# A change to a kernel

A Trainium2 kernel in raw Bass. Each change is traced through the code before it is run; then its result is given, and at the end why.

## The inputs

From the reference program:

~~~python
kernel_name = 'mk_gnn_preln_d4_gnn_r8_87c4cf'
~~~

The reference program's inputs, by name, type and shape:

~~~text
x: float32 [6250, 128]
src: int32 [206250]
dst: int32 [206250]
edge_attr_128: float32 [206250, 128]
edge_attr_2: float32 [206250, 2]
edge_weight: float32 [206250]
L1_gnn_mW1: float32 [258, 128]
L1_gnn_mb1: float32 [128]
L1_gnn_mW2: float32 [128, 128]
L1_gnn_mb2: float32 [128]
L1_gnn_uW1: float32 [256, 128]
L1_gnn_ub1: float32 [128]
L1_gnn_uW2: float32 [128, 128]
L1_gnn_ub2: float32 [128]
L1_gnn_gamma: float32 [128]
L1_gnn_beta: float32 [128]
L2_gnn_weight: float32 [128, 128]
L2_gnn_bias: float32 [128]
L3_gnn_W1: float32 [3, 128, 128]
L3_gnn_b1: float32 [3, 128]
L3_gnn_g1: float32 [3, 128]
L3_gnn_be1: float32 [3, 128]
L3_gnn_W2: float32 [3, 128, 128]
L3_gnn_b2: float32 [3, 128]
L3_gnn_g2: float32 [3, 128]
L3_gnn_be2: float32 [3, 128]
~~~

## The kernel

This version passes the check below. Parts that the changes do not touch are left out, as marked.

~~~python
from contextlib import ExitStack
import concourse.bass as bass
from concourse import mybir
FP32 = mybir.dt.float32
I32 = mybir.dt.int32
ALU = mybir.AluOpType
ACT = mybir.ActivationFunctionType
ENG = mybir.EngineType
NODES = 6250
EDGES = 206250
F = 128
P = 128
BLOCKS = -(-NODES // P)
# ... lines 14 to 17 left out
SG = -(-STEPS // P)
# ... lines 19 to 30 left out
LAYERS = 3
CHUNK = 4
CHUNKS = BLOCKS // CHUNK
C1 = CHUNKS + 1
WN = 2
WCOLS = WN * BLOCKS
# ... lines 37 to 43 left out
NP = BLOCKS * P
# ... lines 45 to 47 left out
def build_gnn(nc, x, src, dst, weight, attr128, attr2T, mW1, mb1, mW2, mb2, uW1, ub1, uW2, ub2, gamma, beta,
              W2g, bias2g, L3W1T, L3b1, L3g1, L3be1, L3W2T, L3b2, L3g2, L3be2, out):
    ctx = ExitStack()
    with ctx:
        def sb(name, shape, dt=FP32):
            return ctx.enter_context(nc.sbuf_tensor(name, shape, dt))
        def sem(name):
            return ctx.enter_context(nc.semaphore(name))
# ... lines 56 to 67 left out
        H = sb("H", [P, BLOCKS, F])
        ACC = sb("ACC", [P, BLOCKS, 2 * F + 1])
        T1 = sb("T1", [P, BLOCKS, F])
        BIG = sb("BIG", [P, 2 * NP])
        HT = BIG[:, 0:NP]
# ... lines 73 to 93 left out
        WR = ACCf[:, WG * (P + RUN):WG * (2 * P + RUN)]
        LOF = BIG[:, 0:WG * P]
        CODEF = BIG[:, WG * P:2 * WG * P]
# ... lines 97 to 100 left out
        OA = BIG[:, NP:NP + RING * QW * P].rearrange("p (s c) -> p s c", c=P)
        OR = T1f[:, WINDOWS:WINDOWS + RING * QW * 2 * WCOLS].rearrange("p (s c) -> p s c", c=2 * WCOLS)
        assert WINDOWS + RING * QW * 2 * WCOLS <= NP and NP + RING * QW * P <= 2 * NP - WINDOWS
        WB = [ACCf[:, k * NP:(k + 1) * NP] for k in range(2)]
        CB = [HT.bitcast(BF16)[:, k * NP:(k + 1) * NP] for k in range(2)]
# ... lines 106 to 111 stand in the diff
        ones = sb("ones", [P, P])
        epsc = sb("epsc", [P, 1])
        mW1s = sb("mW1s", [P, 2 * F])
# ... lines 115 to 119 left out
        lw1 = sb("lw1", [P, F])
        lw2 = sb("lw2", [P, F])
        bc = {}
# ... lines 123 to 125 left out
        g1c = sb("g1c", [P, 1])
        be1c = sb("be1c", [P, 1])
        b1r = sb("b1r", [1, F])
        b2r = sb("b2r", [1, F])
# ... lines 130 to 151 left out
        ST = sb("ST", [P, BLOCKS, 6])
        MV = sb("MV", [P, BLOCKS, 2])
        rstd = sb("rstd", [P, BLOCKS])
# ... lines 155 to 163 left out
        PS = [ctx.enter_context(nc.psum_tensor(f"ps{k}", [P, 512], FP32)) for k in range(8)]
        waits_passed = sem("waits_passed")
        fill_ready, consts, ident_zero = sem("fill_ready"), sem("consts"), sem("ident_zero")
        x_in, weights_in, layer_in = sem("x_in"), sem("weights_in"), sem("layer_weights_in")
# ... lines 168 to 175 left out
        pass_done = sem("pass_done")
# ... lines 177 to 180 left out
        hT_ps, hT_sb = sem("hT_in_psum"), sem("hT_in_sbuf")
        p_ps, p_sb, q_sb = sem("pq_in_psum"), sem("p_in_sbuf"), sem("q_in_sbuf")
        s_ready, sT_ps, sT_sb = sem("mean_hidden_ready"), sem("mean_hiddenT_in_psum"), sem("mean_hiddenT_in_sbuf")
# ... lines 184 to 192 stand in the diff
        wcode_ready, wturned, wcopied = sem("window_rows_ready"), sem("window_rows_turned"), sem("window_table_copied")
        over_ready, over_ps, flag_ready, flag_out = sem("overfull_ready"), sem("overfull_in_psum"), sem("flag_ready"), sem("flag_stored")
        hot_ready, hotw_ready = sem("window_onehots_ready"), sem("window_weighted_ready")
        group_ps, group_out = sem("group_in_psum"), sem("group_copied")
# ... lines 197 to 203 stand in the diff
        parts_ready = sem("h_parts_ready")
        general_sum, general_slots, general_hot, general_staged, general_init = (
            sem("general_sum_ready"), sem("general_slots_free"), sem("general_onehot_ready"), sem("general_indices_staged"), sem("general_pad"))
        general_out = sem("general_table_stored")
# ... lines 208 to 214 stand in the diff
                body(i * 2 + 1, CHUNK, 1)
            body(CHUNKS, 1, 0)
        def chunks_of_pe(body):
            for c in range(C1):
                body(c, CHUNK if c < CHUNKS else 1, c % 2)
        def pipeline(eng, lag, values, position):
# ... lines 221 to 223 left out
            with eng.Fori(1, BODIES) as i:
# ... lines 225 to 231 left out
        def wait_alone(eng, signal, value):
            eng.wait_ge(signal, value)
            eng.sem_inc(waits_passed, 1)
        def node_store(eng, dram, array, signal):
            eng.dma_start(dram[0:(BLOCKS - 1) * P, :].rearrange("(b p) f -> p b f", p=P),
                          array[:, 0:BLOCKS - 1, :]).then_inc(signal, 16)
            eng.dma_start(dram[(BLOCKS - 1) * P:NODES, :], array[0:LAST, BLOCKS - 1, :]).then_inc(signal, 16)
        def registers(engine, row, i, top, lag=0, n=U):
            _, values = nc.values_load_multi_w_load_instructions(
# ... lines 241 to 243 left out
        def blk(array, c, nb):
            return array[:, bass.ds(c * CHUNK, nb), :]
        def cols(array, c, nb):
            return array[:, bass.ds(c * CHUNK * P, nb * P)]
        def bank(pair, par, nb):
            return PS[pair + par][:, 0:nb * P]
        def bank3(pair, par, nb):
            return bank(pair, par, nb).rearrange("p (b f) -> p b f", f=F)
        def block_pairs(eng, body):
            with eng.Fori(0, BLOCKS // 2) as i:
# ... lines 254 to 259 stand in the diff
        def two_ways(eng, overfull, dense, general):
            with eng.If(overfull == 0):
                dense()
            with eng.Else():
                general()
# ... lines 265 to 270 left out
        def _(sp):
# ... lines 272 to 315 left out
            overfull = flag_of(ENG.SP, sp)
# ... lines 317 to 320 left out
            block_pairs(sp, store_block)
            sp.wait_ge(mat_out[0], 32 * 25)
            sp.wait_ge(mat_out[1], 32 * 24)
            def load_weights(base):
                def body(b, par, i):
                    sp.wait_ge(wsum_ps, base * BLOCKS + b + 1)
                    sp.dma_start(WIN[par], weight_mat[b, :, :]).then_inc(wblk_in[par], 16)
# ... lines 328 to 337 stand in the diff
            sp.wait_ge(h_ready, C1)
            two_ways(sp, overfull, lambda: load_weights(0), lambda: general_table(H, h_ready, C1))
            sp.wait_ge(p_sb, C1 + 1)
# ... lines 341 to 343 left out
            with sp.Fori(0, BODIES) as i:
                first = registers(ENG.SP, start_row, i, EDGES - P)
                for u in range(U):
                    k = u % SLOTS
                    sp.wait_ge(slots_free, i * U + (u + 1))
                    sp.dma_start(HE[:, k, F:2 * F], attr128[bass.ds(first[u], P), :]).then_inc(attr_in[k], 16)
                    sp.dma_start(A2[:, k, :], attr2T[:, bass.ds(first[u], P)]).then_inc(attr_in[k], 16)
            sp.wait_ge(sup_sb, C1 + 1)
# ... lines 352 to 358 stand in the diff
                               (bc["be2"][:, :], L3be2[bass.ds(l, 1), :].broadcast_to([P, F])),
                               (g1c[:, :], L3g1[bass.ds(l * F, F), :]), (be1c[:, :], L3be1[bass.ds(l * F, F), :])):
# ... lines 361 to 367 stand in the diff
        @block.gpsimd
        def _(pool):
            pool.memset(fill[:, :], FAR).then_inc(fill_ready, 1)
            pool.iota(iotai[:, :], pattern=[[1, P]], base=0, channel_multiplier=0).then_inc(fill_ready, 1)
            pool.memset(ones[:, :], 1.0).then_inc(fill_ready, 1)
            pool.iota(sveci[:, :], pattern=[[P, SG]], base=0, channel_multiplier=1).then_inc(consts, 1)
            pool.memset(ident[:, :], 0.0).then_inc(ident_zero, 1)
            pool.wait_ge(ident_zero, 1)
            pool.affine_select(out=ident[:, :], in_=ident[:, :], compare_op=ALU.not_equal, fill=1.0, base=0,
                               pattern=[[-1, P]], channel_multiplier=1).then_inc(consts, 1)
            pool.memset(epsc[:, :], EPS).then_inc(consts, 1)
            pool.memset(SRC[:, TROWS:TROWS + U], 0).then_inc(consts, 1)
            pool.iota(w2i[:, :], pattern=[[WN * P, WG]], base=0, channel_multiplier=WN).then_inc(consts, 1)
# ... lines 381 to 387 left out
            for g in range(WG):
                pool.indirect_dma_start(TD[:, g * P:(g + 1) * P], None, dst_rows, bass.IndirectOffsetOnAxis(ap=twi[:, g:g + 1], axis=0)).then_inc(td_in, 16)
            pool.wait_ge(wstart_ready, 1)
            for g in range(WG):
                for rows, to, n in ((src_rows, SR, P), (dst_rows, DR, RUN), (w_rows, WR, P)):
                    pool.indirect_dma_start(to[:, g * n:(g + 1) * n], None, rows.rearrange("t (c a) -> (t c) a", a=1),
                                            bass.IndirectOffsetOnAxis(ap=wstart[:, g:g + 1], axis=0)).then_inc(wrows_in, 16)
            pool.sem_inc(slots_free, SLOTS)
            pool.sem_inc(general_slots, SLOTS)
            pool.wait_ge(wcopied, WCOPIES)
            def weighted(b, par, i):
                pool.tensor_copy(WS[:, par, :], WW[:, bass.ds(b * WPB, WPB)]).then_inc(ws_ready, 1)
# ... lines 400 to 423 left out
            def general(at):
                wait_alone(pool, general_out, (at + 1) * 32)
                gathers(tables[0], at, general_staged, general_slots, general_gathered)
            nothing = lambda: pool.sem_inc(waits_passed, 1)
            overfull = flag_of(ENG.Pool, pool)
# ... lines 429 to 435 left out
        def _(act):
            for s in copied:
                if s not in (q_sb, agg_sb, o_sb, sup_sb):
                    act.sem_inc(s, 1)
            def stds(n):
                act.wait_ge(aggr_done, n * 6)
                act.activation(rstd[:, :], MV[:, :, 1], ACT.Sqrt, bias=epsc[:, 0:1]).then_inc(std_ready, 1)
            def relu_norm(n):
                act.wait_ge(norm_ready, n)
                def body(c, nb, par):
                    for j in range(nb):
                        b = c * CHUNK + j
                        last = act.activation(H[:, b, :], X[:, b, :], ACT.Relu, bias=nmr[:, bass.ds(b, 1)], scale=rstd[:, bass.ds(b, 1)])
                    last.then_inc(h_ready, 1)
                chunks(act, body)
            def copy_out(ready, done, to, pair, func=ACT.Copy, base=0, as_blocks=False, **kw):
                def body(c, nb, par):
                    act.wait_ge(ready, base + c + 1)
                    if as_blocks:
                        act.activation(blk(to, c, nb), bank3(pair, par, nb), func, **kw).then_inc(done, 1)
                    else:
                        act.activation(cols(to, c, nb), bank(pair, par, nb), func, **kw).then_inc(done, 1)
                chunks(act, body)
            act.wait_ge(consts, 5)
            stds(1)
            relu_norm(1)
            for k in range(3 * SG):
                act.wait_ge(turned, k + 1)
                act.activation((SRC, REL, WT)[k % 3][:, k // 3 * P:(k // 3 + 1) * P], PS[k % 4][:, 0:P], ACT.Copy).then_inc(turn_copied, 1)
            for k in range(WCOPIES):
                which, n = k % 3, min(4 * P, WINDOWS - k // 3 * 4 * P)
                act.wait_ge(wturned, k + 1)
# ... lines 468 to 474 stand in the diff
                    act.wait_ge(group_ps, b * GROUPS + q + 1 + RING)
                    for pair, to in ((q % 4, CB[par]), (4 + q % 4, WB[par])):
                        last = act.activation(
                            to.rearrange("p (h d) -> p h d", d=P)[:, :, q * QW * WN:(q + 1) * QW * WN].rearrange("p h (w j) -> p h w j", j=WN),
                            PS[pair][:, 0:QW * WCOLS].rearrange("p (w h j) -> p h w j", w=QW, j=WN), ACT.Copy)
                    last.then_inc(group_out, 1)
            act.wait_ge(flag_out, 16)
            block_pairs(act, group_copies)
            stds(2)
            relu_norm(2)
            copy_out(hT_ps, hT_sb, HT, 0)
            copy_out(p_ps, p_sb, T2n, 2, as_blocks=True)
            act.wait_ge(table_out, 32)
            overfull = flag_of(ENG.Activation, act)
            def act_step(i, u, _, on):
                if on(LAG_T):
                    v = (u - LAG_T) % U
                    act.wait_ge(dt_ps, i * U + (u - LAG_T + 1))
                    act.activation(DT[:, v % 2, :], PS[v % 2][:, 0:P], ACT.Copy).then_inc(dt_sb, 1)
# ... lines 494 to 500 left out
            copy_out(u_ps, u_sb, T2, 6, func=ACT.Relu, bias=ub1c[:, 0:1])
            stds(3)
            stds(4)
            relu_norm(4)
            copy_out(hT_ps, hT_sb, HT, 0, base=C1)
            stds(5)
            relu_norm(5)
            def parts(l):
                def first(c, nb, par):
                    act.activation(HP[:, bass.ds(c * CHUNK, nb), 0, :], blk(H, c, nb), ACT.Copy).then_inc(part1, 1)
                def second(c, nb, par):
# ... lines 512 to 533 stand in the diff
            pe.wait_ge(fill_ready, 3)
            for g in range(SG):
                pe.wait_ge(cmp_ready, g + 1)
                mm = pe.matmul(PS[7][:, 0:BLOCKS - 1], ones[:, :], cmp[:, g, :], start=(g == 0), stop=(g == SG - 1))
            mm.then_inc(tau_ready, 1)
            for k in range(3 * SG):
# ... lines 540 to 542 left out
                pe.transpose(PS[k % 4][:, 0:P], (SRCF, RELF, RW)[k % 3][:, k // 3, :], ident[:, :]).then_inc(turned, 1)
            for k in range(WCOPIES):
# ... lines 545 to 548 left out
                for g in range(k // 3 * 4, min(k // 3 * 4 + 4, WG)):
                    mm = pe.transpose(PS[k % 4][:, g % 4 * P:(g % 4 + 1) * P], (LOF, CODEF, WR)[k % 3][:, g * P:(g + 1) * P], ident[:, :])
                mm.then_inc(wturned, 1)
            pe.wait_ge(over_ready, 2)
            pe.matmul(PS[7][0:1, 0:WG], ones[:, 0:1], over[:, :], start=True, stop=True).then_inc(over_ps, 1)
            pe.wait_ge(flag_out, 16)
            pe.wait_ge(wcopied, WCOPIES)
            pe.sem_inc(group_ps, RING)
            def windows(b, par, i):
                for q in range(GROUPS):
# ... lines 559 to 561 left out
                    for j in range(QW):
                        k = q % RING * QW + j
                        pe.matmul(PS[q % 4][:, j * WCOLS:(j + 1) * WCOLS], OA[:, k, :], OR[:, k, 0:WCOLS], start=True, stop=True)
                        mm = pe.matmul(PS[4 + q % 4][:, j * WCOLS:(j + 1) * WCOLS], OA[:, k, :], OR[:, k, WCOLS:2 * WCOLS], start=True, stop=True)
                    mm.then_inc(group_ps, 1)
            block_pairs(pe, windows)
            pe.wait_ge(group_out, BLOCKS * GROUPS + 4)
            overfull = flag_of(ENG.PE, pe)
            def weight_products(base, array):
                def body(b, par, i):
                    pe.wait_ge(wblk_in[par], (i + 1) * 16 + base * 16 * (BLOCKS // 2 + 1 - par))
                    pe.wait_ge(wsum_used, base * BLOCKS + b + 1)
                    for h in range(BLOCKS):
# ... lines 575 to 590 stand in the diff
                        pe.wait_ge(general_gathered[u % SLOTS], (at * BODIES + i) * 32 + 16 * (u // SLOTS + 1))
                        pe.wait_ge(general_hot, at * STEPS + (i * U + u + 1))
                        pe.matmul(PS[4 + u % 4][:, 0:F], D[:, u % 4, :], G[:, u % SLOTS, :], start=True, stop=True).then_inc(general_sum, 1)
            def turn(ready, offset, ps, sb_, array, pair, base=0):
                def body(c, nb, par):
                    pe.wait_ge(ready, c + offset)
                    pe.wait_ge(sb_, base + c)
                    for j in range(nb):
                        mm = pe.transpose(PS[pair + par][:, j * P:(j + 1) * P], array[:, c * CHUNK + j, :], ident[:, :])
                    mm.then_inc(ps, 1)
                chunks_of_pe(body)
            def times(ready, offset, ps, sb_, arrayT, weights, pair, base=0, bias=None):
                def body(c, nb, par):
                    pe.wait_ge(ready, c + offset)
                    pe.wait_ge(sb_, base + c)
                    for j in range(nb):
                        to = PS[pair + par][:, j * P:(j + 1) * P]
                        if bias is not None:
                            pe.matmul(to, ones[0:1, :], bias, start=True, stop=False)
                        mm = pe.matmul(to, arrayT[:, bass.ds((c * CHUNK + j) * P, P)], weights, start=bias is None, stop=True)
                    mm.then_inc(ps, 1)
# ... lines 612 to 618 stand in the diff
            def pq(c, nb, par):
                pe.wait_ge(hT_sb, c + 2)
                pe.wait_ge(p_sb, c)
                pe.wait_ge(q_sb, c)
                for j in range(nb):
                    lhs = HT[:, bass.ds((c * CHUNK + j) * P, P)]
                    pe.matmul(PS[2 + par][:, j * P:(j + 1) * P], lhs, mW1s[:, 0:F], start=True, stop=True)
                    mm = pe.matmul(PS[4 + par][:, j * P:(j + 1) * P], lhs, mW1s[:, F:2 * F], start=True, stop=True)
                mm.then_inc(p_ps, 1)
            chunks_of_pe(pq)
            pe.wait_ge(regs_in, 96)
            pe.wait_ge(q_sb, C1 + 1)
            def pe_step(i, u, b, on):
                if on(LAG_T):
                    v = (u - LAG_T) % U
                    pe.wait_ge(onehot_ready, i * U + (u - LAG_T + 1))
                    pe.transpose(PS[v % 2][:, 0:P], D[:, v % DSLOTS, :], ident[:, :]).then_inc(dt_ps, 1)
                if on(LAG_PRE):
# ... lines 637 to 642 left out
                    pe.matmul(PS[2 + v % 2][:, 0:F], A2[:, v % SLOTS, :], mWcs[:, :], start=False, stop=True).then_inc(pre_ps, 1)
                if on(LAG_SUM):
                    v = (u - LAG_SUM) % U
                    pe.wait_ge(relu_done, i * U + (u - LAG_SUM + 1))
                    pe.matmul(PS[4 + v % 4][:, 0:2 * F + 1], D[:, v % DSLOTS, :], HE[:, v % SLOTS, :], start=True, stop=True).then_inc(sum_ready, 1)
# ... lines 648 to 650 left out
            turn(agg_sb, 2, aT_ps, aT_sb, ACC[:, :, 0:F], 4)
            def update(c, nb, par):
                pe.wait_ge(aT_sb, c + 2)
                pe.wait_ge(u_sb, c)
                pe.matmul(bank(6, par, nb), uW1s[:, 0, :], cols(HT, c, nb), start=True, stop=False)
                pe.matmul(bank(6, par, nb), uW1s[:, 1, :], cols(T2, c, nb), start=False, stop=True).then_inc(u_ps, 1)
            chunks_of_pe(update)
            times(u_sb, 2, o_ps, o_sb, T2, uW2s[:, :], 0)
            turn(h_ready, 2 * C1 + 1, hT_ps, hT_sb, H, 0, base=C1)
            times(hT_sb, C1 + 2, sup_ps, sup_sb, HT, Wgs[:, :], 2)
# ... lines 661 to 672 stand in the diff
            def link(ins):
                ins.then_inc(link_done, 1)
                links[0] += 1
                dve.wait_ge(link_done, links[0])
            for s in (q_sb, agg_sb, o_sb, sup_sb):
                dve.sem_inc(s, 1)
            def per_block(body):
                with dve.Fori(0, BLOCKS // 7) as i:
                    for j in range(7):
                        body(i * 7 + j)
            def statistics(array, n, wait=None):
                if wait is None:
                    per_block(lambda b: dve.bn_stats(ST[:, b, :], array[:, b, :]).then_inc(stats_done, 1))
                wait_alone(dve, stats_done, n * BLOCKS)
                steps = (lambda: dve.tensor_tensor(MV[:, :, 0], ST[:, :, 1], ST[:, :, 4], ALU.add),
                         lambda: dve.tensor_tensor(MV[:, :, 1], ST[:, :, 1], ST[:, :, 4], ALU.subtract),
                         lambda: dve.tensor_tensor(ST[:, :, 2], ST[:, :, 2], ST[:, :, 5], ALU.add),
                         lambda: dve.scalar_tensor_tensor(MV[:, :, 1], MV[:, :, 1], 0.25, MV[:, :, 1], ALU.mult, ALU.mult),
                         lambda: dve.tensor_scalar(MV[:, :, 0], MV[:, :, 0], 0.5, None, ALU.mult),
                         lambda: dve.scalar_tensor_tensor(MV[:, :, 1], ST[:, :, 2], 1.0 / F, MV[:, :, 1], ALU.mult, ALU.add))
                for k, step in enumerate(steps):
                    step().then_inc(aggr_done, 1)
                    dve.wait_ge(aggr_done, (n - 1) * len(steps) + (k + 1))
            def rstds(n):
                dve.wait_ge(std_ready, n)
                dve.reciprocal(rstd[:, :], rstd[:, :]).then_inc(part_done, 1)
                dve.wait_ge(part_done, n)
                dve.scalar_tensor_tensor(nmr[:, :], MV[:, :, 0], -1.0, rstd[:, :], ALU.mult, ALU.mult).then_inc(norm_ready, 1)
            link(dve.memset(X[:, BLOCKS - 1, :], 0.0))
            dve.sem_inc(acc_ready, 1)
# ... lines 703 to 757 left out
            dve.sem_inc(over_ready, 1)
# ... lines 759 to 763 left out
            dve.sem_inc(wcode_ready, 3)
# ... lines 765 to 768 left out
            def onehots(b, par, i):
                for q in range(GROUPS):
                    dve.wait_ge(group_ps, b * GROUPS + q + 1)
                    for j in range(QW):
                        k, w = q % RING * QW + j, bass.ds(b * WPB + q * QW + j, 1)
# ... lines 774 to 776 left out
            block_pairs(dve, onehots)
            dve.wait_ge(group_ps, BLOCKS * GROUPS + RING)
            overfull = flag_of(ENG.DVE, dve)
            def weight_sums(base, array):
                def body(b, par, i):
                    dve.wait_ge(wsum_ps, base * BLOCKS + b + 3)
# ... lines 783 to 789 stand in the diff
                def rest2(c, nb, par):
                    dve.wait_ge(part3, l * C1 + c + 1)
                    dve.tensor_tensor(HP[:, bass.ds(c * CHUNK, nb), 2, :], ACC[:, bass.ds(c * CHUNK, nb), 0:F], HP[:, bass.ds(c * CHUNK, nb), 1, :],
# ... lines 793 to 806 stand in the diff
                                         ALU.is_equal, ALU.mult if weighted else ALU.bypass).then_inc(signal, 1)
            def accumulate(i, u, at, to, width, sums, slots):
                dve.wait_ge(sums, at * STEPS + (i * U + u + 1))
                dve.wait_ge(slots, at * STEPS + (i * U + u + SLOTS))
                dve.tensor_tensor(to, to, PS[4 + u % 4][:, 0:width], ALU.add).then_inc(slots, 1)
            def pass_sums(at, array, weighted):
                with dve.Fori(0, BODIES) as i:
                    b = registers(ENG.DVE, blk_row, i, BLOCKS - 1)
                    for u in range(U + 2):
                        if u < U:
                            onehot(i, u, weighted)
                        if u >= 2:
                            accumulate(i, u - 2, at, array[:, b[u - 2], :], F, general_sum, general_slots)
                wait_alone(dve, general_slots, (at + 1) * STEPS + SLOTS)
# ... lines 821 to 824 left out
            def q_out(c, nb, par):
# ... lines 826 to 828 left out
                last.then_inc(q_sb, 1)
# ... lines 830 to 833 left out
            dve.sem_inc(acc_ready, 1)
            def dve_step(i, u, b, on):
                if on(0):
                    onehot(i, u, False, DSLOTS, onehot_ready)
                if on(LAG_PRE):
# ... lines 839 to 841 left out
                    dve.tensor_tensor(HE[:, v % SLOTS, 0:F], PS[2 + v % 2][:, 0:F], G[:, v % SLOTS, :], ALU.add).then_inc(hid_ready, 1)
# ... lines 843 to 862 left out
            wide = lambda n, nb: bc[n][:, :].rearrange("p (a f) -> p a f", a=1).broadcast_to([P, nb, F])
# ... lines 864 to 874 left out
            def normed(n, to, signal, base):
                wait_alone(dve, norm_ready, n)
                def body(c, nb, par):
                    for j in range(nb):
                        b = c * CHUNK + j
                        last = dve.tensor_scalar(to[:, b, :], to[:, b, :], MV[:, b, 0:1], rstd[:, bass.ds(b, 1)], ALU.subtract, ALU.mult)
                    last.then_inc(signal, 1)
                chunks(dve, body)
            def times_plus(array, scale, shift, plus, signal_a, a0, signal_b):
                def one(c, nb, par):
                    dve.tensor_tensor(blk(array, c, nb), blk(array, c, nb), wide(scale, nb), ALU.mult).then_inc(signal_a, 1)
                def two(c, nb, par):
                    dve.wait_ge(signal_a, a0 + c + 1)
                    dve.tensor_tensor(blk(array, c, nb), blk(array, c, nb), wide(shift, nb) if plus is None else blk(plus, c, nb),
                                      ALU.add).then_inc(signal_b, 1)
                chunks(dve, one)
                chunks(dve, two)
# ... lines 892 to 894 left out
            def add_to_x(c, nb, par):
                dve.wait_ge(o_sb, c + C1 + 2)
                dve.tensor_tensor(blk(X, c, nb), blk(X, c, nb), blk(T1, c, nb), ALU.add).then_inc(s_ready, 1)
# ... lines 898 to 901 left out
            def support_out(c, nb, par):
                dve.wait_ge(sup_ps, c + 1)
                dve.tensor_copy(blk(T1, c, nb), bank3(2, par, nb)).then_inc(sup_sb, 1)
            chunks(dve, support_out)
            def bias_init(c, nb, par):
                dve.tensor_copy(blk(H, c, nb), wide("bias2g", nb)).then_inc(s_ready, 1)
            dve.wait_ge(hT_sb, 2 * C1 + 1)
            chunks(dve, bias_init)
            dve.wait_ge(s_ready, 6 * C1)
            two_ways(dve, overfull, lambda: weight_sums(1, H), lambda: pass_sums(1, H, True))
            def relu_to_x(c, nb, par):
                dve.scalar_tensor_tensor(blk(X, c, nb), blk(H, c, nb), 0.0, blk(X, c, nb), ALU.max, ALU.add).then_inc(s_ready, 1)
            chunks(dve, relu_to_x)
            dve.wait_ge(s_ready, 7 * C1)
            statistics(X, 5)
# ... lines 917 to 945 stand in the diff
            dve.wait_ge(s_ready, 8 * C1)
            dve.sem_inc(out_ready, 1)
_INS = ["x", "src", "dst", "edge_weight", "edge_attr_128", "edge_attr_2", "L1_gnn_mW1", "L1_gnn_mb1", "L1_gnn_mW2", "L1_gnn_mb2",
# ... lines 949 to 970 left out
~~~

## The check

Each version is built for the chip and then run in the instruction-level simulator with its race detector on. The run must end, and the outputs must be finite and agree with the reference within bounds. A version can fail by a data race, a semaphore race, a deadlock, NaN or inf, wrong values, a read of memory that it has not written, or a refusal by the build. The simulator fills memory that was never written with NaN and refuses most reads of bytes that still belong to an earlier tile.

## Change 1, to the kernel above

~~~diff
--- before.py
+++ after.py
@@ -106,6 +106,7 @@
         WIN = [BIG[:, k * NP:(k + 1) * NP] for k in range(2)]
         HP = BIG[:, 0:3 * NP // 2].bitcast(BF16).rearrange("p (b k f) -> p b k f", k=3, f=F)
         CIN = [BIG[:, 3 * NP // 2:2 * NP].bitcast(BF16), REL_WT[:, 0:NP // 2].bitcast(BF16)]
+        NB_O, NB_OT, NB_Z, NB_ZT, NB_Y, NB_S = ([ACC[:, 2 * k + par, 0:F] for par in range(2)] for k in range(6))
         ident = sb("ident", [P, P])
         iota = sb("iota", [P, P])
         iotai = T1[:, 1, :].bitcast(I32)
@@ -184,9 +185,12 @@
         agg_ps, agg_sb, aT_ps, aT_sb = sem("agg_in_psum"), sem("agg_in_sbuf"), sem("aggT_in_psum"), sem("aggT_in_sbuf")
         u_ps, u_sb, o_ps, o_sb = sem("updT_in_psum"), sem("updT_in_sbuf"), sem("upd_in_psum"), sem("upd_in_sbuf")
         sup_ps, sup_sb = sem("support_in_psum"), sem("support_in_sbuf")
-        oT_ps, oT_sb, z_ps, z_sb = sem("outT_in_psum"), sem("outT_in_sbuf"), sem("z_in_psum"), sem("z_in_sbuf")
+        oT_ps, oT_sb, z_ps = sem("outT_in_psum"), sem("outT_in_sbuf"), sem("z_in_psum")
+        z_stats, z_aggr, z_std, z_rstd = sem("z_stats_ready"), sem("z_mean_var_ready"), sem("z_std_ready"), sem("z_rstd_ready")
+        y_stats, y_aggr, y_std, y_rstd = sem("y_stats_ready"), sem("y_mean_var_ready"), sem("y_std_ready"), sem("y_rstd_ready")
         zn_ready, zT_ps, zT_sb = sem("z_normed"), sem("zT_in_psum"), sem("zT_in_sbuf")
-        y_ps, y_sb, yn_ready, gelu_done = sem("y_in_psum"), sem("y_in_sbuf"), sem("y_normed"), sem("layer_out_ready")
+        y_ps, y_normed, y_scaled, yn_ready = sem("y_in_psum"), sem("y_normed"), sem("y_scaled"), sem("y_plus_h_ready")
+        h_shifted, gelu_done = sem("h_shifted"), sem("layer_out_ready")
         layer_used, out_ready, out_stored = sem("layer_weights_used"), sem("out_ready"), sem("out_stored")
         dlast_out, dlb_in = sem("dlast_stored"), sem("dlast_rows_in")
         tw_ready, td_in, wstart_ready, wrows_in = sem("window_tile_ready"), sem("window_tile_in"), sem("window_start_ready"), sem("window_rows_in")
@@ -197,7 +201,7 @@
         mat_out = [sem(f"matrix_block_stored{k}") for k in range(2)]
         wblk_in = [sem(f"weight_block_in{k}") for k in range(2)]
         cblk_in = [sem(f"count_block_in{k}") for k in range(2)]
-        wsum_ps, wsum_used, csum_ps, csum_used = sem("dense_sum_ready"), sem("dense_sum_used"), sem("count_sum_ready"), sem("count_sum_used")
+        wsum_ps, wsum_used, csum_ps, osum_ready = sem("dense_sum_ready"), sem("dense_sum_used"), sem("count_sum_ready"), sem("out_sum_ready")
         ws_ready = sem("block_weights_staged")
         csum_part = sem("count_sum_part_added")
         part1, part2, part3 = sem("h_part1_ready"), sem("h_rest1_ready"), sem("h_part2_ready")
@@ -208,7 +212,7 @@
         general_gathered = [sem(f"general_gathered{k}") for k in range(SLOTS)]
         gathered = [sem(f"gathered{k}") for k in range(SLOTS)]
         attr_in = [sem(f"attr_in{k}") for k in range(SLOTS)]
-        copied = (hT_sb, p_sb, q_sb, sT_sb, agg_sb, aT_sb, u_sb, o_sb, sup_sb, oT_sb, z_sb, zT_sb, y_sb)
+        copied = (hT_sb, p_sb, q_sb, sT_sb, agg_sb, aT_sb, u_sb, o_sb, sup_sb)
         def chunks(eng, body):
             with eng.Fori(0, CHUNKS // 2) as i:
                 body(i * 2, CHUNK, 0)
@@ -254,6 +258,22 @@
                 body(i * 2, 0, i)
                 body(i * 2 + 1, 1, i)
             body(BLOCKS - 1, 0, BLOCKS // 2)
+        def staggered(eng, stages):
+            head = -(-max(lag for lag, _ in stages) // 2) + 1
+            def apart(b):
+                for lag, body in stages:
+                    if 0 <= b - lag < BLOCKS:
+                        body(b - lag, (b - lag) % 2, (b - lag) // 2)
+            for b in range(2 * head):
+                apart(b)
+            with eng.Fori(head, BLOCKS // 2) as i:
+                for u in range(2):
+                    for lag, body in stages:
+                        body(i * 2 + (u - lag), (u - lag) % 2, i + (u - lag) // 2)
+            for b in range(BLOCKS - 1, BLOCKS + max(lag for lag, _ in stages)):
+                apart(b)
+        def again(v):
+            return not isinstance(v, int) or v >= 2
         def flag_of(engine, eng):
             eng.wait_ge(flag_out, 16)
             return nc.values_load(flag_tab[0:1, 0:1], engines=[engine], min_val=0, max_val=P * WG)
@@ -328,10 +348,16 @@
                 block_pairs(sp, body)
             def load_counts(l):
                 sp.wait_ge(wsum_used, 2 * BLOCKS + 2)
-                def body(b, par, i):
-                    sp.wait_ge(csum_ps, l * BLOCKS + b + 1)
+                def body(b, par, _):
+                    if again(b):
+                        sp.wait_ge(csum_ps, l * BLOCKS + (b - 1))
                     sp.dma_start(CIN[par], count_mat[b, :, :]).then_inc(cblk_in[par], 16)
-                block_pairs(sp, body)
+                body(0, 0, 0)
+                body(1, 1, 0)
+                with sp.Fori(1, BLOCKS // 2) as i:
+                    body(i * 2, 0, i)
+                    body(i * 2 + 1, 1, i)
+                body(BLOCKS - 1, 0, BLOCKS // 2)
             def general_table(array, signal, count):
                 wait_alone(sp, signal, count)
                 node_store(sp, tables[0], array, general_out)
@@ -352,7 +378,7 @@
             two_ways(sp, overfull, lambda: load_weights(1), lambda: general_table(T1, sup_sb, C1 + 1))
             with sp.Fori(0, LAYERS) as l:
                 wait_alone(sp, layer_used, l)
-                wait_alone(sp, gelu_done, l * C1)
+                wait_alone(sp, gelu_done, l * BLOCKS)
                 for to, of in ((lw1[:, :], L3W1T[bass.ds(l * F, F), :]), (lw2[:, :], L3W2T[bass.ds(l * F, F), :]),
                                (b1r[:, :], L3b1[bass.ds(l, 1), :]), (b2r[:, :], L3b2[bass.ds(l, 1), :]),
                                (bc["g2"][:, :], L3g2[bass.ds(l, 1), :].broadcast_to([P, F])),
@@ -361,7 +387,7 @@
                     sp.dma_start(to, of).then_inc(layer_in, 16)
                 sp.wait_ge(slots_free, STEPS + SLOTS)
                 sp.wait_ge(h_ready, 4 * C1)
-                two_ways(sp, overfull, lambda: load_counts(l), lambda: general_table(H, gelu_done, l * C1))
+                two_ways(sp, overfull, lambda: load_counts(l), lambda: general_table(H, gelu_done, l * BLOCKS))
             sp.wait_ge(out_ready, 1)
             node_store(sp, out, X, out_stored)
             sp.wait_ge(out_stored, 32)
@@ -468,7 +494,6 @@
                 act.activation((LO, CODE, WW)[which][:, k // 3 * 4 * P:k // 3 * 4 * P + n], PS[k % 4][:, 0:n], ACT.Copy).then_inc(wcopied, 1)
             act.sem_inc(group_out, 4)
             act.sem_inc(wsum_used, 2)
-            act.sem_inc(csum_used, 2)
             def group_copies(b, par, i):
                 act.wait_ge(mat_out[par], i * 32)
                 for q in range(GROUPS):
@@ -512,22 +537,33 @@
                     act.wait_ge(part2, l * C1 + c + 1)
                     act.activation(HP[:, bass.ds(c * CHUNK, nb), 1, :], ACC[:, bass.ds(c * CHUNK, nb), 0:F], ACT.Copy).then_inc(part3, 1)
                 act.wait_ge(h_ready, 4 * C1)
-                wait_alone(act, gelu_done, l * C1)
+                wait_alone(act, gelu_done, l * BLOCKS)
                 chunks(act, first)
                 chunks(act, second)
             with act.Fori(0, LAYERS) as l:
+                done = lambda v: l * BLOCKS + (v + 1)
+                def turned_sum(v, par, _):
+                    act.wait_ge(oT_ps, done(v))
+                    if again(v):
+                        act.wait_ge(z_ps, done(v - 2))
+                    act.activation(NB_OT[par], PS[2][:, 0:P], ACT.Copy).then_inc(oT_sb, 1)
+                def gelu_z(v, par, _):
+                    act.wait_ge(zT_ps, done(v))
+                    if again(v):
+                        act.wait_ge(y_ps, done(v - 2))
+                    act.activation(NB_ZT[par], PS[3][:, 0:P], ACT.Gelu, bias=be1c[:, 0:1], scale=g1c[:, 0:1]).then_inc(zT_sb, 1)
+                def std_z(v, par, _):
+                    act.wait_ge(z_aggr, done(v))
+                    act.activation(rstd[:, par:par + 1], MV[:, par, 1:2], ACT.Sqrt, bias=epsc[:, 0:1]).then_inc(z_std, 1)
+                def std_y(v, par, _):
+                    act.wait_ge(y_aggr, done(v))
+                    act.activation(rstd[:, 2 + par:3 + par], MV[:, 2 + par, 1:2], ACT.Sqrt, bias=epsc[:, 0:1]).then_inc(y_std, 1)
+                def layer_out(v, par, _):
+                    act.wait_ge(yn_ready, done(v))
+                    act.activation(H[:, v, :], NB_Y[par], ACT.Gelu).then_inc(gelu_done, 1)
                 two_ways(act, overfull, lambda: parts(l), lambda: act.sem_inc(waits_passed, 1))
-                copy_out(oT_ps, oT_sb, HT, 0, base=l * C1)
-                copy_out(z_ps, z_sb, T1, 2, base=l * C1, as_blocks=True)
-                stds(l * 2 + 6)
-                act.wait_ge(layer_in, l * 128 + 128)
-                copy_out(zT_ps, zT_sb, HT, 4, func=ACT.Gelu, base=l * C1, bias=be1c[:, 0:1], scale=g1c[:, 0:1])
-                copy_out(y_ps, y_sb, T1, 6, base=l * C1, as_blocks=True)
-                stds(l * 2 + 7)
-                def layer_out(c, nb, par):
-                    act.wait_ge(yn_ready, l * C1 + c + 1)
-                    act.activation(blk(H, c, nb), blk(T1, c, nb), ACT.Gelu).then_inc(gelu_done, 1)
-                chunks(act, layer_out)
+                wait_alone(act, layer_in, l * 128 + 128)
+                staggered(act, ((1, turned_sum), (3, gelu_z), (2, std_z), (4, std_y), (4, layer_out)))
         @block.tensor
         def _(pe):
             pe.wait_ge(consts, 5)
@@ -575,16 +611,6 @@
                         mm = pe.matmul(PS[par][:, 0:F], WIN[par][:, h * P:(h + 1) * P], array[:, h, :], start=(h == 0), stop=(h == BLOCKS - 1))
                     mm.then_inc(wsum_ps, 1)
                 block_pairs(pe, body)
-            def count_products(l):
-                def body(b, par, i):
-                    pe.wait_ge(cblk_in[par], (i + 1) * 16 + l * (16 * (BLOCKS // 2 + 1 - par)))
-                    pe.wait_ge(csum_used, l * BLOCKS + b + 1)
-                    for h in range(BLOCKS):
-                        mm = pe.matmul(PS[par][:, 0:3 * F], CIN[par][:, h * P:(h + 1) * P], HP[:, h, :, :].rearrange("p k f -> p (k f)"),
-                                       start=(h == 0), stop=(h == BLOCKS - 1))
-                    mm.then_inc(csum_ps, 1)
-                wait_alone(pe, parts_ready, (l + 1) * C1)
-                block_pairs(pe, body)
             def step_sums(at):
                 with pe.Fori(0, BODIES) as i:
                     for u in range(U):
@@ -612,7 +638,6 @@
                 chunks_of_pe(body)
             pe.wait_ge(weights_in, 16 * 15)
             pe.sem_inc(wsum_ps, 2)
-            pe.sem_inc(csum_ps, 2)
             pe.wait_ge(h_ready, C1)
             two_ways(pe, overfull, lambda: weight_products(0, H), lambda: step_sums(0))
             turn(h_ready, C1 + 1, hT_ps, hT_sb, H, 0)
@@ -661,12 +686,46 @@
             pe.wait_ge(sup_sb, C1 + 1)
             two_ways(pe, overfull, lambda: weight_products(1, T1), lambda: step_sums(1))
             with pe.Fori(0, LAYERS) as l:
-                two_ways(pe, overfull, lambda: count_products(l), lambda: step_sums(l + 2))
-                pe.wait_ge(layer_in, l * 128 + 128)
-                turn(pass_done, l * C1 + 1, oT_ps, oT_sb, T1, 0, base=l * C1)
-                times(oT_sb, l * C1 + 2, z_ps, z_sb, HT, lw1[:, :], 2, base=l * C1, bias=b1r[:, :])
-                turn(zn_ready, l * C1 + 1, zT_ps, zT_sb, T1, 4, base=l * C1)
-                times(zT_sb, l * C1 + 2, y_ps, y_sb, HT, lw2[:, :], 6, base=l * C1, bias=b2r[:, :])
+                done = lambda v: l * BLOCKS + (v + 1)
+                def products(b, par, i):
+                    pe.wait_ge(cblk_in[par], (i + 1) * 16 + l * (16 * (BLOCKS // 2 + 1 - par)))
+                    if again(b):
+                        pe.wait_ge(osum_ready, done(b - 2))
+                    for h in range(BLOCKS):
+                        mm = pe.matmul(PS[par][:, 0:3 * F], CIN[par][:, h * P:(h + 1) * P], HP[:, h, :, :].rearrange("p k f -> p (k f)"),
+                                       start=(h == 0), stop=(h == BLOCKS - 1))
+                    mm.then_inc(csum_ps, 1)
+                def turn_sum(v, par, _):
+                    pe.wait_ge(osum_ready, done(v))
+                    if not isinstance(v, int) or v:
+                        pe.wait_ge(oT_sb, done(v - 1))
+                    pe.transpose(PS[2][:, 0:P], NB_O[par], ident[:, :]).then_inc(oT_ps, 1)
+                def times_w1(v, par, _):
+                    pe.wait_ge(oT_sb, done(v))
+                    if again(v):
+                        pe.wait_ge(zn_ready, done(v - 2))
+                    pe.matmul(PS[4 + par][:, 0:F], ones[0:1, :], b1r[:, :], start=True, stop=False)
+                    pe.matmul(PS[4 + par][:, 0:F], NB_OT[par], lw1[:, :], start=False, stop=True).then_inc(z_ps, 1)
+                def turn_z(v, par, _):
+                    pe.wait_ge(zn_ready, done(v))
+                    if not isinstance(v, int) or v:
+                        pe.wait_ge(zT_sb, done(v - 1))
+                    pe.transpose(PS[3][:, 0:P], NB_Z[par], ident[:, :]).then_inc(zT_ps, 1)
+                def times_w2(v, par, _):
+                    pe.wait_ge(zT_sb, done(v))
+                    if again(v):
+                        pe.wait_ge(y_normed, done(v - 2))
+                    pe.matmul(PS[6 + par][:, 0:F], ones[0:1, :], b2r[:, :], start=True, stop=False)
+                    pe.matmul(PS[6 + par][:, 0:F], NB_ZT[par], lw2[:, :], start=False, stop=True).then_inc(y_ps, 1)
+                nodes = ((1, turn_sum), (2, times_w1), (3, turn_z), (4, times_w2))
+                def dense():
+                    wait_alone(pe, parts_ready, (l + 1) * C1)
+                    staggered(pe, ((0, products),) + nodes)
+                def general():
+                    step_sums(l + 2)
+                    staggered(pe, nodes)
+                wait_alone(pe, layer_in, l * 128 + 128)
+                two_ways(pe, overfull, dense, general)
         @block.vector
         def _(dve):
             links = [0]
@@ -783,7 +842,7 @@
                     dve.tensor_tensor(array[:, b, :], array[:, b, :], PS[par][:, 0:F], ALU.add).then_inc(wsum_used, 1)
                 block_pairs(dve, body)
                 dve.wait_ge(wsum_used, (base + 1) * BLOCKS + 2)
-            def count_sums(l):
+            def rest_parts(l):
                 def rest1(c, nb, par):
                     dve.wait_ge(part1, l * C1 + c + 1)
                     dve.tensor_tensor(ACC[:, bass.ds(c * CHUNK, nb), 0:F], blk(H, c, nb), HP[:, bass.ds(c * CHUNK, nb), 0, :], ALU.subtract).then_inc(part2, 1)
@@ -793,14 +852,6 @@
                                       ALU.subtract).then_inc(parts_ready, 1)
                 chunks(dve, rest1)
                 chunks(dve, rest2)
-                def body(b, par, i):
-                    dve.wait_ge(csum_ps, l * BLOCKS + b + 3)
-                    for k in (2, 1, 0):
-                        dve.tensor_tensor(T1[:, b, :], T1[:, b, :], PS[par][:, k * F:(k + 1) * F], ALU.add).then_inc(csum_used if k == 0 else csum_part, 1)
-                        if k:
-                            dve.wait_ge(csum_part, (l * BLOCKS + b) * 2 + 3 - k)
-                block_pairs(dve, body)
-                wait_alone(dve, csum_used, (l + 1) * BLOCKS + 2)
             def onehot(i, u, weighted, slots=4, signal=general_hot):
                 col = bass.ds(i * U + u, 1)
                 return dve.tensor_scalar(D[:, u % slots, :], iota[:, :], REL[:, col], WT[:, col] if weighted else None,
@@ -917,29 +968,69 @@
             rstds(5)
             dve.wait_ge(h_ready, 4 * C1)
             with dve.Fori(0, LAYERS) as l:
-                wait_alone(dve, gelu_done, l * C1)
-                def out_init(c, nb, par):
-                    dve.tensor_tensor(blk(T1, c, nb), blk(H, c, nb), ACC[:, bass.ds(c * CHUNK, nb), F:2 * F], ALU.add).then_inc(agg_sb, 1)
-                chunks(dve, out_init)
-                wait_alone(dve, agg_sb, (l + 2) * C1 + 1)
-                two_ways(dve, overfull, lambda: count_sums(l), lambda: pass_sums(l + 2, T1, False))
-                dve.sem_inc(pass_done, C1)
-                wait_alone(dve, z_sb, (l + 1) * C1 + 1)
-                statistics(T1, l * 2 + 6)
-                rstds(l * 2 + 6)
-                normed(l * 2 + 6, T1, zn_ready, 0)
-                wait_alone(dve, y_sb, (l + 1) * C1 + 1)
-                statistics(T1, l * 2 + 7)
-                rstds(l * 2 + 7)
+                done = lambda v: l * BLOCKS + (v + 1)
+                wait_alone(dve, gelu_done, l * BLOCKS)
                 wait_alone(dve, layer_in, l * 128 + 128)
-                def shifted_h(c, nb, par):
-                    dve.tensor_tensor(blk(H, c, nb), blk(H, c, nb), wide("be2", nb), ALU.add).then_inc(q_sb, 1)
-                chunks(dve, shifted_h)
-                normed(l * 2 + 7, T1, q_sb, 0)
-                wait_alone(dve, q_sb, (l * 3 + 3) * C1 + 1)
-                times_plus(T1, "g2", None, H, q_sb, (l * 3 + 3) * C1 + 1, yn_ready)
+                def out_sum(v, par, _):
+                    if again(v):
+                        dve.wait_ge(oT_ps, done(v - 2))
+                    dve.tensor_tensor(NB_O[par], H[:, v, :], ACC[:, v, F:2 * F], ALU.add).then_inc(csum_part, 1)
+                    dve.wait_ge(csum_ps, done(v))
+                    for n, k in enumerate((2, 1, 0)):
+                        dve.wait_ge(csum_part, (l * BLOCKS + v) * 3 + (n + 1))
+                        dve.tensor_tensor(NB_O[par], NB_O[par], PS[par][:, k * F:(k + 1) * F], ALU.add).then_inc(osum_ready if k == 0 else csum_part, 1)
+                def general_out_sum(v, par, _):
+                    if again(v):
+                        dve.wait_ge(oT_ps, done(v - 2))
+                    dve.tensor_copy(NB_O[par], T1[:, v, :]).then_inc(osum_ready, 1)
+                def stats_z(v, par, _):
+                    dve.wait_ge(z_ps, done(v))
+                    dve.bn_stats(ST[:, par, :], PS[4 + par][:, 0:F]).then_inc(z_stats, 1)
+                    wait_alone(dve, z_stats, done(v))
+                    dve.bn_aggr(MV[:, par, :], ST[:, par, :]).then_inc(z_aggr, 1)
+                def stats_y(v, par, _):
+                    dve.wait_ge(y_ps, done(v))
+                    dve.bn_stats(ST[:, 2 + par, :], PS[6 + par][:, 0:F]).then_inc(y_stats, 1)
+                    wait_alone(dve, y_stats, done(v))
+                    dve.bn_aggr(MV[:, 2 + par, :], ST[:, 2 + par, :]).then_inc(y_aggr, 1)
+                def shift_h(v, par, _):
+                    if again(v):
+                        dve.wait_ge(yn_ready, done(v - 2))
+                    dve.tensor_tensor(NB_S[par], H[:, v, :], bc["be2"][:, :], ALU.add).then_inc(h_shifted, 1)
+                def norm_z(v, par, _):
+                    dve.wait_ge(z_std, done(v))
+                    dve.reciprocal(rstd[:, par:par + 1], rstd[:, par:par + 1]).then_inc(z_rstd, 1)
+                    dve.wait_ge(z_rstd, done(v))
+                    if again(v):
+                        dve.wait_ge(zT_ps, done(v - 2))
+                    dve.tensor_scalar(NB_Z[par], PS[4 + par][:, 0:F], MV[:, par, 0:1], rstd[:, par:par + 1], ALU.subtract, ALU.mult).then_inc(zn_ready, 1)
+                def norm_y(v, par, _):
+                    dve.wait_ge(y_std, done(v))
+                    dve.reciprocal(rstd[:, 2 + par:3 + par], rstd[:, 2 + par:3 + par]).then_inc(y_rstd, 1)
+                    dve.wait_ge(y_rstd, done(v))
+                    if again(v):
+                        dve.wait_ge(gelu_done, done(v - 2))
+                    dve.tensor_scalar(NB_Y[par], PS[6 + par][:, 0:F], MV[:, 2 + par, 0:1], rstd[:, 2 + par:3 + par], ALU.subtract, ALU.mult).then_inc(y_normed, 1)
+                    dve.wait_ge(y_normed, done(v))
+                    dve.tensor_tensor(NB_Y[par], NB_Y[par], bc["g2"][:, :], ALU.mult).then_inc(y_scaled, 1)
+                    dve.wait_ge(y_scaled, done(v))
+                    dve.wait_ge(h_shifted, done(v))
+                    dve.tensor_tensor(NB_Y[par], NB_Y[par], NB_S[par], ALU.add).then_inc(yn_ready, 1)
+                nodes = ((2, stats_z), (4, stats_y), (4, shift_h), (2, norm_z), (4, norm_y))
+                def dense():
+                    rest_parts(l)
+                    wait_alone(dve, parts_ready, (l + 1) * C1)
+                    staggered(dve, ((0, out_sum),) + nodes)
+                def general():
+                    def out_init(c, nb, par):
+                        dve.tensor_tensor(blk(T1, c, nb), blk(H, c, nb), ACC[:, bass.ds(c * CHUNK, nb), F:2 * F], ALU.add).then_inc(agg_sb, 1)
+                    chunks(dve, out_init)
+                    wait_alone(dve, agg_sb, (l + 2) * C1 + 1)
+                    pass_sums(l + 2, T1, False)
+                    staggered(dve, ((0, general_out_sum),) + nodes)
+                two_ways(dve, overfull, dense, general)
                 dve.sem_inc(layer_used, 1)
-            dve.wait_ge(gelu_done, LAYERS * C1)
+            dve.wait_ge(gelu_done, LAYERS * BLOCKS)
             def final(c, nb, par):
                 dve.tensor_tensor(blk(X, c, nb), blk(X, c, nb), blk(H, c, nb), ALU.add).then_inc(s_ready, 1)
             chunks(dve, final)
~~~

### Trace

1. Inventory, in diff order.
 - NB_* alias ACC[:, 0..11, 0:F], six pairs.
 - z_*, y_* and h_shifted semaphores are added; z_sb, y_sb and csum_used go. `copied` loses its last four entries.
 - `staggered` and `again` are added.
 - load_counts has a new wait, and gelu_done now counts 49 per layer.
 - ACT loses its csum_used priming and gets turned_sum, gelu_z, std_z, std_y and layer_out.
 - PE loses its csum_ps priming and gets products, turn_sum, times_w1, turn_z and times_w2 on PS[0..7].
 - DVE gets out_sum, stats_z/y, shift_h and norm_z/y. The final wait changes to LAYERS * BLOCKS.

2. `staggered` coverage. BLOCKS = 49, and the largest lag is 4 on every engine, so head = 3. The prologue runs b = 0..5, the loop i = 3..23 gives b = 6..47, and the tail is range(48, 53). Lag 4 at b = 5 gives v = 1; in the loop i=3,u=0 gives v = 2, par (0-4)%2 = 0, index 3-2 = 1; the tail reaches v = 48 at b = 52. Each lag covers 0..48 once, and v stays in bounds.

3. Count loads. For b = 2, `sp.wait_ge(csum_ps, l * BLOCKS + (b - 1))` asks for 1, so block 0 has finished with CIN[0]. For b = 48 it asks for 47, so block 46 is finished. Blocks 0 and 1 have no such wait, but SP waited gelu_done >= l*49, which follows every product of the earlier layer. In layer 0, wsum_used and h_ready stand in front. PE expects 16*(i+1) plus 16*25 or 16*24 per layer, which matches 25 even and 24 odd blocks.

4. Could starting values be off by the removed priming? csum_ps, oT_sb and zT_sb now start at 0, and `done(v)` = l*49+v+1 counts from 0. csum_part gets 3 per block: the first add, k=2 and k=1. The waits are 3m+1, 3m+2 and 3m+3; the k=0 add raises osum_ready. For v = 48, l = 2, m = 146, the last wait is 441 = 147*3. Counts agree.

5. Could the engines form a cycle? At step b PE runs products(b), turn_sum(b-1), times_w1(b-2), turn_z(b-3), times_w2(b-4). It needs osum(b-1), oT_sb(b-2), zn(b-3), zT_sb(b-4) and y_normed(b-6), all from step b-1 or earlier. ACT turned_sum and gelu_z need only PE step b. DVE out_sum, stats_z and stats_y need PE step b. ACT std_z and std_y then need those statistics. DVE norm_z and norm_y come after both statistics in its order and need the two stds. layer_out is last on ACT and needs norm_y. At b = 6 this resolves in exactly that order; in the tail, stages only drop out. No cycle appears.

6. PSUM banks. The Trainium skill's PSUM page says different engines must not meet in one bank and quadrant.
 - PS[par]: products(v) waits osum_ready(v-2), raised on DVE's last read.
 - PS[2]: turn_sum(v) waits oT_sb(v-1), ACT's read.
 - PS[3]: turn_z waits zT_sb(v-1).
 - PS[4+par]: times_w1 waits zn_ready(v-2), and the statistics read precedes it through z_stats.
 - PS[6+par]: times_w2 waits y_normed(v-2).
 Bias and product groups start with start=True and have separate banks, so neither clears another's bits; 3F = 384 columns fit a bank.

7. First two blocks of a layer skip the v-2 waits of step 6, and block 0 skips the v-1 waits. Does layer 1 block 0 overwrite a live bank? PE waits `parts_ready` for 26; DVE raises it after waiting gelu_done 49, which follows all earlier reads. On the general side step_sums writes PS[4..7] after general_hot, which DVE raises only after the same wait, and turn_sum(0) needs osum_ready. Ordered.

8. NB slots, written by name before reading.
 - NB_O(v): DVE waits oT_ps(v-2).
 - NB_OT: ACT waits z_ps(v-2).
 - NB_Z: DVE waits zT_ps(v-2).
 - NB_ZT: ACT waits y_ps(v-2).
 - NB_Y: DVE waits gelu_done(v-2).
 - NB_S: DVE waits yn_ready(v-2).
 Every reader waits the producer's done(v); norm_y also waits h_shifted before using NB_S.

9. Do NB slots collide with ACC columns still wanted? out_sum reads ACC[:, v, F:2*F], disjoint from 0:F. rest1 writes 0:F, ACT's second and DVE's rest2 read it, and DVE waits all parts_ready before out_sum. ACT and PE touch NB only after osum_ready. The next rest1 is behind gelu_done. Closed.

10. Small operands, same-engine hazards. The Trainium skill's VectorE page warns that its pipeline flush does not make a read-after-write safe. z_stats separates bn_stats from bn_aggr; z_rstd separates reciprocal from its use; y_normed and y_scaled separate norm_y's steps. MV and rstd of slot par are rewritten only after z_ps(v), and PE issued that product after zn_ready(v-2). The y side goes through y_ps(v) and y_normed(v-2). ST reuse follows aggr through ACT's z_std. Each lane has 6 statistics in and 2 out; only one tensor input is in PSUM.

11. H. layer_out(v) overwrites H[:, v, :] after yn_ready(v), which follows shift_h(v) by h_shifted and out_sum(v) by csum_part. Products read HP, not H. The H reads that build HP ended before parts_ready. The general table store of H precedes its gathers, whose sums precede layer_out.

12. Weights. SP issues eight loads, 128, after layer_used and gelu_done. PE and DVE wait 128(l+1) before the branch, ACT before its stages. SP's loads need nothing from PE's new early wait. Earlier readers of bc, g1c, b1r and lw1 are all behind the last gelu_done. In layer 0 rstd is rewritten after relu_norm(5), which DVE's h_ready wait covers.

13. Removed waits. pass_done and q_sb are no longer used in layers. agg_sb remains only in the general branch, where every layer adds 13: (l+2)*13+1 is reached. The final wait of 147 equals 3*49. Uses in omitted lines cannot be checked.

14. Forecast. No fault is found. The riskiest access is DVE's in-place chain over single-slot rstd/MV columns beside ACT's Sqrt write; z_ps after `pe.wait_ge(zn_ready, done(v - 2))` closes it. The version is expected to pass; leftover risk lies in unseen aliases and builder limits.

Verdict before the run: it passes the check (chance of passing: 86 in 100).

### Result

The version passed the check.

## Why change 1 passed

A near version failed with a data race:

~~~text
PsumBankConflict: PSUM bank conflict (core 0): PE WRITE(ps2) and the earlier Activation READ(ps2) both use PSUM bank 2, partitions 0-31, and nothing orders them: the earlier instruction is Activation instruction #5254 and engine PE is only synchronized with Activation instructions through #5253.
Prior Instruction I-3617 : ACT Activation wait:S[outT_in_psum]>=R[Activation_tmp_3614] out=[dt.float32@ACC_set+514:[[12593, 128], [1, 128]]] in=[dt.float32@ps2_set:[[512, 128], [1, 128]], 0, 1, 0] func=ActivationFunctionType.Copy  update:S[outT_in_sbuf]++1
[cut]
~~~

From that version to this one:

~~~diff
--- before.py
+++ after.py
@@ -547,10 +547,10 @@
                     if again(v):
                         act.wait_ge(z_ps, done(v - 2))
-                    act.activation(NB_OT[par], PS[2][:, par * P:(par + 1) * P], ACT.Copy).then_inc(oT_sb, 1)
+                    act.activation(NB_OT[par], PS[2][:, 0:P], ACT.Copy).then_inc(oT_sb, 1)
                 def gelu_z(v, par, _):
                     act.wait_ge(zT_ps, done(v))
                     if again(v):
                         act.wait_ge(y_ps, done(v - 2))
-                    act.activation(NB_ZT[par], PS[3][:, par * P:(par + 1) * P], ACT.Gelu, bias=be1c[:, 0:1], scale=g1c[:, 0:1]).then_inc(zT_sb, 1)
+                    act.activation(NB_ZT[par], PS[3][:, 0:P], ACT.Gelu, bias=be1c[:, 0:1], scale=g1c[:, 0:1]).then_inc(zT_sb, 1)
                 def std_z(v, par, _):
                     act.wait_ge(z_aggr, done(v))
@@ -698,7 +698,7 @@
                 def turn_sum(v, par, _):
                     pe.wait_ge(osum_ready, done(v))
-                    if again(v):
-                        pe.wait_ge(oT_sb, done(v - 2))
-                    pe.transpose(PS[2][:, par * P:(par + 1) * P], NB_O[par], ident[:, :]).then_inc(oT_ps, 1)
+                    if not isinstance(v, int) or v:
+                        pe.wait_ge(oT_sb, done(v - 1))
+                    pe.transpose(PS[2][:, 0:P], NB_O[par], ident[:, :]).then_inc(oT_ps, 1)
                 def times_w1(v, par, _):
                     pe.wait_ge(oT_sb, done(v))
@@ -709,7 +709,7 @@
                 def turn_z(v, par, _):
                     pe.wait_ge(zn_ready, done(v))
-                    if again(v):
-                        pe.wait_ge(zT_sb, done(v - 2))
-                    pe.transpose(PS[3][:, par * P:(par + 1) * P], NB_Z[par], ident[:, :]).then_inc(zT_ps, 1)
+                    if not isinstance(v, int) or v:
+                        pe.wait_ge(zT_sb, done(v - 1))
+                    pe.transpose(PS[3][:, 0:P], NB_Z[par], ident[:, :]).then_inc(zT_ps, 1)
                 def times_w2(v, par, _):
                     pe.wait_ge(zT_sb, done(v))
~~~

The easiest place to break is the pair of turning banks, because PS[2] and PS[3] each serve every block while all other stages alternate two banks. PE issues `turn_sum` of block v while ACT may still be copying block v-1 out of PS[2]. The passing version orders them with `pe.wait_ge(oT_sb, done(v - 1))`, and `turn_z` does the same with `zT_sb`; `oT_sb` is raised by ACT's own read of the bank.

The near version wrote `PS[2][:, par * P:(par + 1) * P]` and waited only `done(v - 2)`. That keeps the two column halves apart in bytes, but both halves lie in one bank. Its message names PE WRITE(ps2) against Activation READ(ps2), bank 2, with PE synchronized through #5253 and the read being #5254, one Activation instruction later. That read updates `outT_in_sbuf`, so it is `turned_sum`, likely of block v-1.

The deciding rule is in the message and in the Trainium skill's PSUM page: two engines on one bank and quadrant need an order even at disjoint columns, and on the chip an overlap raises an error and can return wrong data. PS[3] had the same column halves and the same wait on `done(v - 2)`; no message shows a conflict there. Elsewhere the banks alternate by `par`, so waits on v-2 suffice: `osum_ready`, `zn_ready` and `y_normed` follow the last reads. The chip itself was not run.

The trace in hindsight. The forecast was right. Step 6 decided it: it tests each bank against the reader's semaphore and quotes `oT_sb(v-1)` and `zT_sb(v-1)` for the two single banks, which is exactly what the near version lacked. Recounted and correct: 441 = 147*3 in step 4, 13 chunks and 26 in step 7, eight loads making 128 in step 12, 147 in step 13. Step 14 is false in "single-slot rstd/MV columns": `par` and `2 + par` give two columns per stage, four in all. It also names that chain as the riskiest access, while the shown failure lay in PS[2]. The pass settles, for the simulator and the paths that this run executed, the doubts of steps 13 and 14 over omitted lines, unseen aliases and builder limits.

To carry over. When stages of different engines are overlapped block by block, check each PSUM bank rather than each column range: a bank and quadrant used for every block needs an order after the read of block v-1, while banks alternated by parity need one after the read of v-2.
